# A change to a kernel

A Trainium2 kernel in raw Bass for eight cores. Each change is traced through the code before it is run; then its result is given, and at the end why.

## The inputs

The reference program's inputs, by name, type and shape, before any split over the cores:

~~~text
L0_attn_x: float32 [8, 2048, 1024]
L0_attn_Wq: float32 [1024, 1024]
L0_attn_Wk: float32 [1024, 1024]
L0_attn_Wv: float32 [1024, 1024]
L0_attn_Wo: float32 [1024, 1024]
L0_attn_gamma: float32 [1024]
L0_attn_beta: float32 [1024]
L0_attn_Wg1: float32 [1024, 64]
L0_attn_Wg2: float32 [64, 1024]
L0_ffn_W: float32 [1024, 1024]
L0_ffn_b: float32 [1024]
L0_ffn_lora_down: float32 [4, 100]
L0_ffn_lora_up: float32 [50, 4]
L0_ffn_down_aux: float32 [100, 1024]
L0_ffn_up_aux: float32 [1024, 50]
~~~

## The kernel

This version passes the check below. Parts that the changes do not touch are left out, as marked.

~~~python
import numpy as np
import ml_dtypes
import concourse.bass as bass
import concourse.mybir as mybir
from concourse.bass_utils import run_bass_kernel_spmd
F32 = mybir.dt.float32
BF16 = mybir.dt.bfloat16
I32 = mybir.dt.int32
AF = mybir.ActivationFunctionType
ALU = mybir.AluOpType
T = 2048
E = 1024
H = 16
DH = 64
CH = 128
NCH = T // CH
NPAIR = H // 2
NTILE = T // 128
TB = 256
NB = T // TB
EPS = 1e-5
NRING = 8
WQ, WK, WV, WF, WO = range(5)
BF = np.dtype(ml_dtypes.bfloat16)
def A(ten, row0, col0, dims, rowcount=None):
    stride = ten.shape[1]
    if rowcount is None:
        rowcount = ten.shape[0] - row0
    return bass.AP(ten, row0 * stride + col0, [[stride, rowcount]] + list(dims))
def _build_slopes(n):
    def po2(m):
        start = 2.0 ** (-(2.0 ** (-(np.log2(m) - 3))))
        return [start * start ** i for i in range(m)]
    if np.log2(n).is_integer():
        return po2(n)
    closest = 2 ** int(np.floor(np.log2(n)))
    return po2(closest) + _build_slopes(2 * closest)[0::2][: n - closest]
# ... lines 38 to 64 left out
        maskt=maskt.astype(BF), lamqb=lamqb.astype(BF), lamkb=lamkb.astype(BF),
        lamcb=lamcb.astype(BF), identb=np.eye(128, dtype=BF))
def block_steps(b, fill):
    g, h, t = 2 * b, 2 * b + 1, 2 * b + 4
    n = len(fill)
    at = {i: [] for i in range(-1, n)}
    after_o = max(fill.index(("O", b - 1, 3)), 7)
    after_f = fill.index(("F", b, 3)) if ("F", b, 3) in fill else 0
    at[-1] += ([("t1", b)] if b >= 2 else []) + [("s", g, 0)]
    at[0] += [("s", g, 1), ("kt", g)]
    if b == 1:
        at[1] += [("nt", 1)]
        at[3] += [("gd", b, 0)]
        at[4] += [("gd", b, 1)]
    else:
        at[1] += [("gd", b, 0)]
        at[3] += [("gd", b, 1)]
    at[2] += [("qkv", g), ("sv", g), ("kvm", g), ("ost", g), ("kvd", g + 1)]
    if b == 1:
        at[2] += [("y", 1)]
        at[4] += [("xst", 6), ("xst", 7)]
        at[5] += [("xn", 6), ("xn", 7)]
    at[5] += [("no", g)]
    at[after_o] += [("nt", g), ("s", h, 0)]
    at[after_o + 1] += [("s", h, 1), ("kt", h), ("y", g)]
    at[after_o + 2] += [("qkv", h), ("sv", h), ("kvm", h), ("ost", h), ("kvd", h + 1)]
    last = min(max(after_o + 5, 13), n - 3)
    if t < NTILE:
        at[max(after_f + 1, 9)] += [("xt", t)]
        at[max(after_f + 2, 12)] += [("xt", t + 1)]
    at[last] += [("no", h)]
    if t + 2 < NTILE:
        at[last] += [("xst", t + 2), ("xst", t + 3)]
        at[last + 1] += [("xn", t + 2), ("xn", t + 3)]
    at[last + 1] += [("nt", h), ("qh", g + 2), ("qh", h + 2)]
    at[min(last + 3, n - 1)] += [("y", h)]
    s = list(at[-1])
    for i, u in enumerate(fill):
        s.append(u)
        s += at[i]
    return s
def four(kind, b):
    return [(kind, b, u) for u in range(4)]
def make_steps():
    s = [("ld", WQ, 0), ("ld", WQ, 1), ("xst", 0), ("ld", WQ, 2), ("xst", 1), ("xn", 0), ("xt", 0),
         ("ld", WQ, 3), ("xn", 1), ("xt", 1)]
    s += [("st", WQ, 0, 0), ("st", WQ, 1, 0), ("xst", 2), ("ld", WQ, 4), ("xn", 2),
          ("st", WQ, 2, 0), ("xst", 3), ("ld", WQ, 5), ("xt", 2), ("st", WQ, 3, 0), ("xn", 3),
          ("st", WQ, 4, 0), ("xt", 3), ("ld", WQ, 6), ("ld", WQ, 7), ("small",)]
    s += [("ld", w, k) for w in (WK, WF, WV) for k in range(8)]
    s += [("st", WQ, 5, 0), ("st", WQ, 0, 1), ("st", WQ, 1, 1), ("st", WQ, 2, 1), ("st", WQ, 6, 0),
          ("st", WQ, 3, 1), ("st", WQ, 4, 1), ("st", WQ, 7, 0), ("st", WQ, 5, 1), ("st", WQ, 6, 1),
          ("st", WQ, 7, 1)]
    s += [("st", WK, 0, 0), ("st", WK, 1, 0), ("lp",), ("st", WK, 2, 0), ("lu", 0), ("lu", 1),
          ("st", WK, 3, 0), ("t1", 0), ("st", WK, 4, 0), ("t1", 1), ("st", WK, 5, 0), ("gd", 0, 0),
          ("st", WK, 6, 0), ("gd", 0, 1), ("st", WK, 7, 0)]
    for u in range(4):
        s += [("K", 1, u), ("st", WF, 2 * u, 0), ("st", WF, 2 * u + 1, 0)]
    for u in range(2):
        s += [("F", 1, u)] + [("st", WV, 4 * u + k, 0) for k in range(4)]
    s += [("ld", WO, k) for k in range(6)] + [("qh", 0), ("kvd", 0), ("qh", 1), ("ld", WO, 6),
                                              ("ld", WO, 7)]
    s += [("s", 0, 0), ("V", 1, 0), ("s", 0, 1), ("kt", 0), ("V", 1, 1), ("qkv", 0),
          ("sv", 0), ("kvm", 0), ("ost", 0), ("kvd", 1), ("V", 1, 2), ("s", 1, 0), ("F", 1, 2),
          ("xst", 4), ("xst", 5), ("V", 1, 3), ("s", 1, 1), ("kt", 1), ("F", 1, 3), ("no", 0),
          ("xn", 4), ("xn", 5), ("nt", 0), ("xt", 4), ("qkv", 1), ("sv", 1), ("kvm", 1), ("ost", 1),
          ("kvd", 2), ("qh", 2), ("qh", 3), ("xt", 5), ("y", 0), ("no", 1)]
    s += block_steps(1, four("Q", 2) + four("K", 2) + four("O", 0) + four("V", 2))
    for b in range(2, NB - 2):
        s += block_steps(b, four("O", b - 1) + four("F", b) + four("Q", b + 1) + four("K", b + 1)
                         + four("V", b + 1))
    b = NB - 2
    s += block_steps(b, four("O", b - 1) + four("Q", b + 1) + four("K", b + 1) + four("V", b + 1))
    b = NB - 1
    g, h = 2 * b, 2 * b + 1
    s += [("t1", b), ("s", g, 0), ("F", b - 1, 0), ("s", g, 1), ("kt", g), ("F", b - 1, 1),
          ("gd", b, 0), ("qkv", g), ("sv", g), ("kvm", g), ("ost", g), ("F", b - 1, 2), ("gd", b, 1),
          ("s", h, 0), ("F", b - 1, 3), ("s", h, 1), ("O", b - 1, 0), ("no", g), ("O", b - 1, 1),
          ("qkv", h), ("sv", h), ("ost", h), ("O", b - 1, 2), ("nt", g), ("O", b - 1, 3), ("F", b, 0),
          ("y", g), ("no", h), ("F", b, 1), ("F", b, 2), ("nt", h), ("F", b, 3), ("y", h),
          ("OL", 0, 0), ("OL", 0, 1), ("OL", 1, 0), ("OL", 1, 1)]
    return s
def build():
    nc = bass.Bass("TRN2", target_bir_lowering=False)
    dx = nc.dram_tensor("x", [T, E], F32, kind="ExternalInput").ap()
    dxt = nc.dram_tensor("xt", [NB * 128, 2048], F32, kind="ExternalInput").ap()
    dws = [nc.dram_tensor(n, [E, E], F32, kind="ExternalInput").ap()
           for n in ("wq", "wk", "wv", "wt", "wo")]
    dwg1 = nc.dram_tensor("wg1", [128, 512], F32, kind="ExternalInput").ap()
    dwg2 = nc.dram_tensor("wg2", [128, 512], F32, kind="ExternalInput").ap()
    dcol = nc.dram_tensor("cols", [128, 24], F32, kind="ExternalInput").ap()
    dldown = nc.dram_tensor("ldownt", [100, 4], F32, kind="ExternalInput").ap()
    dlup = nc.dram_tensor("lup", [50, 4], F32, kind="ExternalInput").ap()
    ddaux = nc.dram_tensor("daux", [100, E], F32, kind="ExternalInput").ap()
    duaux = nc.dram_tensor("uauxt", [50, E], F32, kind="ExternalInput").ap()
    dmaskt = nc.dram_tensor("maskt", [128, H * CH], BF16, kind="ExternalInput").ap()
    dlamqb = nc.dram_tensor("lamqb", [128, 1024], BF16, kind="ExternalInput").ap()
    dlamkb = nc.dram_tensor("lamkb", [128, 1024], BF16, kind="ExternalInput").ap()
    dlamcb = nc.dram_tensor("lamcb", [128, 512], BF16, kind="ExternalInput").ap()
    didb = nc.dram_tensor("identb", [128, 128], BF16, kind="ExternalInput").ap()
    dy = nc.dram_tensor("y", [NB * 128, 2048], F32, kind="ExternalOutput").ap()
    cur = 16768
    off = {}
    def mk(name, shape, dt, at=None):
        nonlocal cur
        size = shape[1] * (2 if dt == BF16 else 4)
        if at is None:
            cur = (cur + 63) // 64 * 64
            at = cur
            cur += size
        off[name] = at
        return nc.alloc_sbuf_tensor_at(name, shape, dt, offset=at)
    WS = [mk(n, [128, 8192], BF16) for n in ("WQ", "WK", "WV", "WF", "WO")]
    WG1 = mk("WG1", [128, 1024], BF16)
    WG2 = mk("WG2", [128, 512], BF16)
    RING = [mk(f"RING{i}", [128, 1024], F32) for i in range(NRING)]
    XN = [mk(f"XN{i}", [128, 1024], BF16) for i in range(2)]
    XNT = [mk(f"XNT{i}", [128, 2048], BF16) for i in range(2)]
    QT = [mk(f"QT{i}", [128, 2048], BF16) for i in range(2)]
    KT = [mk(f"KT{i}", [128, 2048], BF16) for i in range(2)]
    VO = [mk(f"VO{i}", [128, 2048], BF16) for i in range(2)]
    G = [mk(f"G{i}", [128, 2048], BF16) for i in range(2)]
    TH = mk("TH", [128, 2048], F32)
    UN = mk("UN", [128, 1024], BF16)
    YT = mk("YT", [128, 2048], BF16)
    SAB = mk("SAB", [128, 2048], BF16)
    QH = [mk(f"QH{i}", [128, 1024], BF16) for i in range(2)]
    KTM = mk("KTM", [128, 1024], BF16)
    KVS = [mk(f"KVS{i}", [128, 512], BF16) for i in range(2)]
    KVD = mk("KVD", [128, 512], BF16)
    ON = mk("ON", [128, 1024], BF16)
    SG = [mk(f"SG{i}", [128, 512], F32) for i in range(2)]
    MASKT = mk("MASKT", [128, 2048], BF16)
    LAMQB = mk("LAMQB", [128, 1024], BF16)
    LAMKB = mk("LAMKB", [128, 1024], BF16)
    LAMCB = mk("LAMCB", [128, 512], BF16)
    IDB = mk("IDB", [128, 128], BF16)
    WARM = mk("WARM", [128, 1], BF16)
# ... lines 203 to 205 left out
    COLS = mk("COLS", [128, 24], F32)
    HALF = mk("HALF", [128, 16], F32)
    BSX = [mk(f"BSX{i}", [128, 12], F32) for i in range(2)]
    BSO = [mk(f"BSO{i}", [128, 12], F32) for i in range(2)]
    MVX = [mk(f"MVX{i}", [128, 2], F32) for i in range(2)]
    RSX = [mk(f"RSX{i}", [128, 1], F32) for i in range(2)]
    MVO = [mk(f"MVO{i}", [128, 2], F32) for i in range(2)]
    RSO = [mk(f"RSO{i}", [128, 2], F32) for i in range(2)]
    VEX = [mk(f"VEX{i}", [128, 1], F32) for i in range(2)]
    VEO = [mk(f"VEO{i}", [128, 1], F32) for i in range(2)]
    EXPO = mk("EXPO", [128, 1], F32)
    LUPB = mk("LUPB", [50, 64], BF16)
    LDB = mk("LDB", [100, 64], BF16)
    assert cur <= 229344, f"sbuf over budget: {cur}"
    DAUXB = mk("DAUXB", [100, 1024], BF16, at=off["SAB"])
    UAUXB = mk("UAUXB", [50, 1024], BF16, at=off["SAB"] + 2048)
    PR = [nc.alloc_psum_tensor(f"pr{i}", [128, 512], F32) for i in range(4)]
    PS = nc.alloc_psum_tensor("ps", [128, 1024], F32)
    PO = nc.alloc_psum_tensor("po", [128, 1024], F32)
    BANK = [PR[0][:], PR[1][:], PS[:, 0:512], PS[:, 512:1024],
            PR[2][:], PR[3][:], PO[:, 0:512], PO[:, 512:1024]]
    def sem(name):
        return nc.alloc_semaphore(name)
# ... lines 229 to 247 left out
    s_xte = sem("xnt_stored")
    s_w = {(w, k): sem(f"w{w}_{k}_loaded") for w in range(5) for k in range(8)}
    s_kv0 = sem("kv_zeroed")
    s_u = sem("unit_summed")
    s_ua = sem("unit_stored_act")
    s_ud = sem("unit_stored_dve")
    s_qh = sem("qh_scaled")
    s_s = sem("scores_summed")
    s_mk = sem("scores_masked")
# ... lines 257 to 264 left out
    s_no = sem("o_normed")
    s_un = sem("o_affine")
    s_y = sem("y_ready")
    s_res = sem("residual_added")
    s_fin = sem("last_residual_added")
    STEPS = make_steps()
    LOADS = [("x", t) for t in range(6)]
    for b in range(NB):
        LOADS += [("r", b, 0), ("r", b, 1)]
        if 2 * b + 7 < NTILE:
            LOADS += [("x", 2 * b + 6), ("x", 2 * b + 7)]
    RPOS = {e: n for n, e in enumerate(LOADS)}
    def loaded(e):
        return s_ring[RPOS[e] % NRING], 16 * (RPOS[e] // NRING + 1)
    def slot(e):
        return RING[RPOS[e] % NRING]
    TURNS = []
    for st in STEPS:
        if st[0] in ("Q", "K", "V", "F", "O", "OL", "lp", "lu", "t1", "xt", "kt", "nt", "kvm"):
            TURNS.append(st)
        elif st[0] == "gd":
            TURNS += [st + (0,), st + (1,)]
    TURN = {u: n for n, u in enumerate(TURNS)}
    OTHER = {"xt": s_xte, "kt": s_ktm, "nt": s_un, "kvm": s_kv}
    STREAM = {}
    for st in STEPS:
        if st[0] == "st" and st[2] == 7:
            STREAM[st] = [("st", "QKVF"[st[1]], st[3], u) for u in range(4)]
    SUM, EMPTIED = {}, {}
    na, nd, nu = 0, 0, 0
    for st in STEPS:
        for u in STREAM.get(st, [st + (0,), st + (1,)] if st[0] == "gd" else [st]):
            if u[0] in OTHER:
                EMPTIED[u] = (OTHER[u[0]], u[1] + 1 + (u == ("nt", NCH - 1)))
            elif u in TURN or st in STREAM:
                nu += 1
                SUM[u] = nu
                if u[0] in ("O", "OL"):
                    nd += 1
                    EMPTIED[u] = (s_ud, nd)
                else:
                    na += 1
                    EMPTIED[u] = (s_ua, na)
    def bank(u):
        return PR[TURN[u] % 4]
    def bank16(u):
        return PR[TURN[u] % 4][:].bitcast(BF16)
    def summed(u):
        return s_u, SUM[u]
    def bank_free(u):
        n = TURN[u]
        if n >= 8:
            return EMPTIED[TURNS[n - 4]]
        return EMPTIED[("st", "Q", n % 4 // 2, n % 2)]
    def stored(kind, b, u):
        return EMPTIED.get((kind, b, u)) or EMPTIED[("st", kind, b, u)]
    WLOADS = [(w, k) for w in (WQ, WK, WF, WV, WO) for k in range(8)]
    def stream_bank(w, b, u):
        return BANK[4 * b + u if w == WQ else (2, 3, 6, 7)[u]]
    def sp_program(sp):
        sp.dma_start(out=IDB[:], in_=didb).then_inc(s_id, 16)
        def store(b, h):
            sp.wait_ge(s_res, 4 * b + 2 * h + 2)
            n = RPOS[("r", b, h)]
            sp.dma_start(out=dy[b * 128:(b + 1) * 128, h * 1024:(h + 1) * 1024],
                         in_=RING[n % NRING][:]).then_inc(s_out[n % NRING], 16)
        nout = [0] * NRING
        for n, e in enumerate(LOADS):
            i = n % NRING
            if n >= NRING:
                old = LOADS[n - NRING]
                if old[0] == "x":
                    sp.wait_ge(s_xn, old[1] + 1)
                elif old[0] == "r":
                    store(old[1], old[2])
                    nout[i] += 1
                    sp.wait_ge(s_out[i], 16 * nout[i])
            if e[0] == "x":
                if e[1] in (2, 3, 4):
                    sp.wait_ge(s_w[{2: (WQ, 0), 3: (WQ, 2), 4: (WV, 6)}[e[1]]], 16)
                src = dx[e[1] * 128:(e[1] + 1) * 128, :]
            else:
                src = dxt[e[1] * 128:(e[1] + 1) * 128, e[2] * 1024:(e[2] + 1) * 1024]
            sp.dma_start(out=RING[i][:], in_=src).then_inc(s_ring[i], 16)
            if e == ("x", 3):
                sp.dma_start(out=COLS[:], in_=dcol).then_inc(s_cols, 16)
                sp.wait_ge(s_w[(WV, 2)], 16)
                for dst, src in ((LAMQB, dlamqb), (MASKT, dmaskt), (LAMKB, dlamkb), (LAMCB, dlamcb)):
                    sp.dma_start(out=dst[:], in_=src).then_inc(s_m, 16)
        for e in LOADS[-NRING:]:
            if e[0] == "r" and e[1] < NB - 1:
                store(e[1], e[2])
                nout[RPOS[e] % NRING] += 1
        b = NB - 1
        for c in range(2):
            for u in range(2):
                n = RPOS[("r", b, u)]
                if c == 0:
                    sp.wait_ge(s_res, 4 * b + u + 1)
                else:
                    sp.wait_ge(s_fin, u + 1)
                sp.dma_start(
                    out=bass.AP(dy.tensor, b * 128 * 2048 + u * 1024 + c * 128,
                                [[2048, 128], [256, 4], [1, 128]]),
                    in_=A(RING[n % NRING], 0, c * 128, [[256, 4], [1, 128]])).then_inc(s_last, 16)
        for i in range(NRING):
            if nout[i]:
                sp.wait_ge(s_out[i], 16 * nout[i])
        sp.wait_ge(s_last, 64)
    def dve_program(dve):
        nst = 0
        def mean_var(lo, hi, bst, mv):
            nonlocal nst
            dve.bn_stats(out=bst[:, 0:6], in_=lo)
            dve.bn_stats(out=bst[:, 6:12], in_=hi).then_inc(s_bst, 1)
            nst += 1
            dve.wait_ge(s_bst, nst)
            return dve.bn_aggr(out=mv[:], in_=bst[:])
        for st in STEPS:
            kind = st[0]
            if kind == "xst":
                t = st[1]
                src = slot(("x", t))
                dve.wait_ge(*loaded(("x", t)))
                if t >= 2:
                    dve.wait_ge(s_xmv, t - 1)
                    dve.wait_ge(s_xn, t - 1)
                mean_var(src[:, 0:512], src[:, 512:1024], BSX[t % 2], MVX[t % 2]).then_inc(s_xmv, 1)
            elif kind == "xn":
                t = st[1]
# ... lines 395 to 435 left out
            elif kind == "y":
                g = st[1]
                b, c = g // 2, g % 2
                dve.wait_ge(s_un, g + 1)
                dve.wait_ge(*EMPTIED[("gd", b, 1, 1)])
                if b >= 1 and c == 0:
                    dve.wait_ge(*summed(("O", b - 1, 3)))
# ... lines 443 to 461 left out
            elif kind == "OL":
                c, u = st[1], st[2]
                n = 4 * (NB - 1) + 2 * c + u
                dve.wait_ge(*summed(st))
                dve.wait_ge(*stored("F", NB - 1, 2 * u + 1))
                dve.wait_ge(s_res, n - 1)
                dve.tensor_tensor(out=SG[n % 2][:], in0=bank(st)[:],
                                  in1=A(G[(NB - 1) % 2], 0, u * 1024 + c * 128, [[256, 4], [1, 128]]),
                                  op=ALU.mult).then_inc(s_ud, 1)
                if c == 1:
                    dve.wait_ge(*EMPTIED[st])
                    dve.wait_ge(*loaded(("r", NB - 1, u)))
                    acc = A(slot(("r", NB - 1, u)), 0, c * 128, [[256, 4], [1, 128]])
                    dve.tensor_tensor(out=acc, in0=acc,
                                      in1=A(SG[n % 2], 0, 0, [[128, 4], [1, 128]]),
                                      op=ALU.add).then_inc(s_fin, 1)
    def act_program(act):
        act.wait_ge(s_id, 16)
        act.activation(out=WARM[:], in_=IDB[:, 0:1], func=AF.Silu)
        def ffn_out(b, u, psum, st):
            if b >= 2:
                act.wait_ge(*EMPTIED[("O", b - 2, u)])
            if b == 0 and u == 0:
                act.wait_ge(s_cols, 16)
            for i in range(2):
                oc = 2 * u + i
                ins = act.activation(out=G[b % 2][:, oc * 256:(oc + 1) * 256],
                                     in_=psum[:, i * 256:(i + 1) * 256],
                                     func=AF.Silu, bias=COLS[:, oc:oc + 1])
            ins.then_inc(s_ua, 1)
        for st in STEPS:
            kind = st[0]
            if kind == "xt":
                t = st[1]
                act.wait_ge(s_xt, t + 1)
                act.activation(out=A(XNT[t // 2 % 2], 0, t % 2 * 128, [[256, 8], [1, 128]]),
                               in_=bank16(st), func=AF.Copy).then_inc(s_xte, 1)
            elif kind == "st" and st[2] == 7:
                w, b = st[1], st[3]
                for u in range(4):
                    v = ("st", "QKVF"[w], b, u)
                    act.wait_ge(*summed(v))
                    if w == WF:
                        ffn_out(b, u, stream_bank(w, b, u), v)
                    else:
                        act.activation(out=(QT, KT, VO)[w][b][:, u * 512:(u + 1) * 512],
                                       in_=stream_bank(w, b, u), func=AF.Silu).then_inc(s_ua, 1)
            elif kind == "lp":
# ... lines 510 to 514 left out
            elif kind == "lu":
                act.wait_ge(*summed(st))
                act.activation(out=U4[64:128, st[1] * 512:(st[1] + 1) * 512],
                               in_=bank(st)[64:128, :], func=AF.Copy).then_inc(s_ua, 1)
            elif kind == "t1":
                b = st[1]
                act.wait_ge(*summed(st))
# ... lines 522 to 525 left out
                ins.then_inc(s_ua, 1)
            elif kind == "gd":
                b, d = st[1], st[2]
                if b >= 1 and d == 0:
                    act.wait_ge(s_y, 2 * b)
                for r in range(2):
                    act.wait_ge(*summed(st + (r,)))
                    act.activation(out=A(TH, 0, (4 * d + r) * 256, [[512, 2], [1, 256]]),
                                   in_=A(bank(st + (r,)), 0, 0, [[256, 2], [1, 256]]),
                                   func=AF.Tanh, scale=0.5).then_inc(s_ua, 1)
            elif kind in ("Q", "K"):
                b, u = st[1], st[2]
                act.wait_ge(*summed(st))
                if kind == "Q" and u == 0 and b >= 2:
                    act.wait_ge(s_qh, 2 * b - 2)
                dst = QT if kind == "Q" else KT
                act.activation(out=dst[b % 2][:, u * 512:(u + 1) * 512],
                               in_=bank(st)[:], func=AF.Silu).then_inc(s_ua, 1)
            elif kind == "V":
                b, u = st[1], st[2]
                act.wait_ge(*summed(st))
                act.activation(out=VO[b % 2][:, u * 512:(u + 1) * 512],
                               in_=bank(st)[:], func=AF.Silu).then_inc(s_ua, 1)
            elif kind == "F":
                b, u = st[1], st[2]
                act.wait_ge(*summed(st))
                ffn_out(b, u, bank(st)[:], st)
            elif kind == "no":
                g = st[1]
                act.wait_ge(s_onm, g + 1)
                if g >= 1:
                    act.wait_ge(s_nt, g)
                act.activation(out=ON[:], in_=A(PO, 0, 0, [[64, 8], [512, 2], [1, 64]]),
                               func=AF.Identity, bias=RSO[g % 2][:, 1:2],
                               scale=RSO[g % 2][:, 0:1]).then_inc(s_no, 1)
            elif kind == "nt":
                g = st[1]
                act.wait_ge(s_nt, g + 1)
# ... lines 564 to 567 left out
                for f in range(8):
                    ins = act.activation(out=UN[:, f * 128:(f + 1) * 128],
                                         in_=bank16(st)[:, f * 128:(f + 1) * 128],
                                         func=AF.Identity, bias=HALF[:, 8 + f:9 + f],
                                         scale=HALF[:, f:f + 1])
                    if g == NCH - 1 and f == 3:
                        ins.then_inc(s_un, 1)
                ins.then_inc(s_un, 1)
    def pe_program(pe):
        def transposes(st, src):
            for f in range(8):
                mm = pe.matmul(bank16(st)[:, f * 128:(f + 1) * 128], src(f), IDB[:],
                               start=(f == 0), stop=(f == 7), is_transpose=True)
            return mm
        def low_rank(b, u, bank0, bank1):
            for j in range(2):
                for r, out in ((0, bank0), (1, bank1)):
                    oc = 2 * (u + r) + j
                    pe.matmul(out[:, j * 256:(j + 1) * 256],
                              U4[64 + 32 * r:96 + 32 * r, oc * 128:(oc + 1) * 128],
                              D4[b % 2][64 + 32 * r:96 + 32 * r, :],
                              start=(j == 0), stop=False, tile_position=(64 + 32 * r, 0))
        for st in STEPS:
# ... lines 591 to 611 left out
            elif kind == "st":
                w, k, b = st[1], st[2], st[3]
                pe.wait_ge(s_w[(w, k)], 16)
                if k == 0 and w == WQ:
                    pe.wait_ge(s_xte, 2 * b + 2)
                for u in range(4):
                    if k == 0 and w == WK:
                        pe.wait_ge(*EMPTIED[("st", "Q", u // 2, 2 + u % 2)])
                    elif k == 0 and w != WQ:
                        pe.wait_ge(*EMPTIED[("st", "K" if w == WF else "F", 0, u)])
                    if k == 0 and w == WF and u % 2 == 0:
                        if u == 0:
                            pe.wait_ge(*EMPTIED[("t1", b)])
                        pe.wait_ge(*EMPTIED[("st", "K", 0, u + 1)])
                        low_rank(b, u, stream_bank(w, b, u), stream_bank(w, b, u + 1))
                    if w == WV:
                        c, n = u // 2, u % 2
                        mm = pe.matmul(stream_bank(w, b, u),
                                       XNT[b][:, k * 256 + c * 128:k * 256 + (c + 1) * 128],
                                       WS[w][:, k * 1024 + n * 512:k * 1024 + (n + 1) * 512],
                                       start=(k == 0), stop=(k == 7))
                    else:
                        for j in range(2):
                            oc = 2 * u + j
                            mm = pe.matmul(stream_bank(w, b, u)[:, j * 256:(j + 1) * 256],
                                           WS[w][:, k * 1024 + oc * 128:k * 1024 + (oc + 1) * 128],
                                           XNT[b][:, k * 256:(k + 1) * 256],
                                           start=(k == 0 and j == 0 and w != WF),
                                           stop=(k == 7 and j == 1))
                    if k == 7:
                        mm.then_inc(s_u, 1)
# ... lines 643 to 655 left out
            elif kind == "t1":
                b = st[1]
                pe.wait_ge(*bank_free(st))
                pe.wait_ge(s_xte, 2 * b + 2)
                if b == 0:
                    pe.wait_ge(*EMPTIED[("lp",)])
                for k in range(8):
                    mm = pe.matmul(bank(st)[:, 0:256], WG1[:, k * 128:(k + 1) * 128],
                                   XNT[b % 2][:, k * 256:(k + 1) * 256],
                                   start=(k == 0), stop=(k == 7))
                mm.then_inc(s_u, 1)
            elif kind == "gd":
                b, d = st[1], st[2]
                u0, u1 = st + (0,), st + (1,)
                pe.wait_ge(*bank_free(u0))
                pe.wait_ge(*bank_free(u1))
                pe.wait_ge(*EMPTIED[("t1", b)])
                for i in range(2):
                    m0 = pe.matmul(bank(u0)[:, i * 256:(i + 1) * 256],
# ... lines 675 to 679 left out
                                   start=(i == 0), stop=(i == 1), tile_position=(64, 0))
                m0.then_inc(s_u, 1)
                m1.then_inc(s_u, 1)
            elif kind in ("Q", "K", "F", "O"):
                b, u = st[1], st[2]
                w = {"Q": WQ, "K": WK, "F": WF, "O": WO}[kind]
                src = YT if kind == "O" else XNT[b % 2]
                pe.wait_ge(*bank_free(st))
                if kind == "F" and u % 2 == 0:
                    if u == 0:
                        pe.wait_ge(*EMPTIED[("t1", b)])
                    pe.wait_ge(*bank_free((kind, b, u + 1)))
                    low_rank(b, u, bank(st), bank((kind, b, u + 1)))
                if kind == "O" and b == 0 and u == 0:
                    for k in range(8):
                        pe.wait_ge(s_w[(WO, k)], 16)
                if kind == "O" and u == 0:
                    pe.wait_ge(s_y, 2 * b + 2)
                if kind == "Q" and u == 0:
                    pe.wait_ge(s_xte, 2 * b + 2)
                for j in range(2):
                    oc = 2 * u + j
                    for k in range(8):
                        mm = pe.matmul(bank(st)[:, j * 256:(j + 1) * 256],
                                       WS[w][:, k * 1024 + oc * 128:k * 1024 + (oc + 1) * 128],
                                       src[:, k * 256:(k + 1) * 256],
                                       start=(j == 0 and k == 0 and kind != "F"),
                                       stop=(j == 1 and k == 7))
                mm.then_inc(s_u, 1)
            elif kind == "V":
                b, u = st[1], st[2]
                c, n = u // 2, u % 2
                pe.wait_ge(*bank_free(st))
                for k in range(8):
                    mm = pe.matmul(bank(st)[:],
                                   XNT[b % 2][:, k * 256 + c * 128:k * 256 + (c + 1) * 128],
                                   WS[WV][:, k * 1024 + n * 512:k * 1024 + (n + 1) * 512],
                                   start=(k == 0), stop=(k == 7))
                mm.then_inc(s_u, 1)
            elif kind == "OL":
                c, u = st[1], st[2]
                pe.wait_ge(*bank_free(st))
                for k in range(8):
                    if k % 4 == 0:
                        pe.wait_ge(s_y, 2 * (NB - 1) + c + 1 + c * (k // 4))
                    for j in range(4):
                        oc = 4 * u + j
                        mm = pe.matmul(bank(st)[:, j * 128:(j + 1) * 128],
                                       WS[WO][:, k * 1024 + oc * 128:k * 1024 + (oc + 1) * 128],
                                       YT[:, k * 256 + c * 128:k * 256 + (c + 1) * 128],
                                       start=(j == 0 and k == 0), stop=(j == 3 and k == 7))
                mm.then_inc(s_u, 1)
            elif kind == "s":
# ... lines 733 to 735 left out
                pe.wait_ge(*stored("K", b, 2 * w + 1))
                if g == 0 and w == 0:
                    pe.wait_ge(*EMPTIED[("st", "V", 0, 1)])
                else:
                    pe.wait_ge(s_mk, 2 * g + w)
                for i in range(4):
                    col = (4 * w + i) * 256 + c * 128
                    for r in range(2):
                        mm = pe.matmul(PS[:, r * 512 + i * 128:r * 512 + (i + 1) * 128],
                                       KT[b % 2][r * 64:(r + 1) * 64, col:col + 128],
                                       QT[b % 2][r * 64:(r + 1) * 64, col:col + 128],
                                       start=(i == 0), stop=(i == 3), tile_position=(64 * r, 0))
                mm.then_inc(s_s, 1)
            elif kind == "qkv":
                g = st[1]
                pe.wait_ge(s_qh, g + 1)
                if g == 0:
                    pe.wait_ge(s_kv0, 1)
                    pe.wait_ge(*EMPTIED[("st", "V", 0, 3)])
                else:
                    pe.wait_ge(s_kv, g)
                    pe.wait_ge(s_no, g)
                for p in range(8):
                    for r in range(2):
                        pe.matmul(PO[:, r * 512 + p * 64:r * 512 + (p + 1) * 64],
                                  QH[g % 2][r * 64:(r + 1) * 64, p * 128:(p + 1) * 128],
                                  KVS[g % 2][r * 64:(r + 1) * 64, p * 64:(p + 1) * 64],
                                  start=(p == 0), stop=False, tile_position=(64 * r, 0))
            elif kind == "sv":
                g = st[1]
                b, c = g // 2, g % 2
                pe.wait_ge(s_mk, 2 * g + 2)
                pe.wait_ge(*stored("V", b, 2 * c + 1))
                for p in range(8):
                    for r in range(2):
                        col = (p // 4) * 1024 + r * 512 + (p % 4) * 128
                        mm = pe.matmul(PO[:, r * 512 + p * 64:r * 512 + (p + 1) * 64],
                                       SAB[:, col:col + 128],
                                       VO[b % 2][:, c * 1024 + (2 * p + r) * 64:
                                                 c * 1024 + (2 * p + r + 1) * 64],
                                       start=False, stop=(p == 7))
                mm.then_inc(s_o, 1)
            elif kind == "kvm":
                g = st[1]
                b, c = g // 2, g % 2
# ... lines 781 to 790 left out
    def pool_program(pool):
# ... lines 792 to 796 left out
        for st in STEPS:
            kind = st[0]
            if kind == "ld":
# ... lines 800 to 803 left out
                if n >= 6:
                    pool.wait_ge(s_w[WLOADS[n - 6]], 16)
                pool.dma_start(out=WS[w][:, k * 1024:(k + 1) * 1024],
                               in_=dws[w][k * 128:(k + 1) * 128, :]).then_inc(s_w[(w, k)], 16)
            elif kind == "small":
                pool.wait_ge(s_zero, 2)
# ... lines 810 to 815 left out
                for i in range(2):
                    pool.dma_start(out=LDB[:, 32 * i:32 * i + 4], in_=dldown).then_inc(s_c, 16)
                    pool.dma_start(out=LUPB[:, 32 * i:32 * i + 4], in_=dlup).then_inc(s_c, 16)
            elif kind == "xst":
                t = st[1]
                pool.wait_ge(s_xmv, t + 1)
# ... lines 822 to 826 left out
                pool.tensor_tensor(out=RSX[t % 2][:], in0=VEX[t % 2][:], in1=EXPO[:],
                                   op=ALU.pow).then_inc(s_xrs, 1)
            elif kind == "ost":
                g = st[1]
                pool.wait_ge(s_omv, g + 1)
# ... lines 832 to 842 left out
            elif kind == "qh" and st[1] < NCH:
                g = st[1]
                b, c = g // 2, g % 2
                pool.wait_ge(*stored("Q", b, 3))
                if g == 0:
                    pool.wait_ge(s_m, 4 * 16)
                if g >= 2:
                    pool.wait_ge(s_o, g - 1)
                pool.tensor_tensor(out=A(QH[g % 2], 0, 0, [[128, 8], [1, 128]]),
                                   in0=A(QT[b % 2], 0, c * 128, [[256, 8], [1, 128]]),
                                   in1=A(LAMQB, 0, 0, [[128, 8], [1, 128]]),
                                   op=ALU.mult).then_inc(s_qh, 1)
            elif kind == "kvd" and st[1] < NCH - 1:
                g = st[1]
                if g == 0:
                    pool.wait_ge(s_kv0, 1)
                else:
                    pool.wait_ge(s_kv, g)
                pool.tensor_tensor(out=KVD[:], in0=KVS[g % 2][:], in1=LAMCB[:],
                                   op=ALU.mult).then_inc(s_kvd, 1)
            elif kind == "O":
# ... lines 864 to 869 left out
                pool.tensor_tensor(out=acc, in0=acc, in1=SG[n % 2][:],
                                   op=ALU.add).then_inc(s_res, 1)
            elif kind == "OL" and st[1] == 0:
                c, u = st[1], st[2]
                n = 4 * (NB - 1) + 2 * c + u
                e = ("r", NB - 1, u)
                pool.wait_ge(*EMPTIED[st])
                pool.wait_ge(*loaded(e))
# ... lines 878 to 887 left out
_NC_CACHE = {}
# ... lines 889 to 897 left out
    def cont(a):
        return np.ascontiguousarray(a, dtype=f32)
# ... lines 900 to 917 left out
    xt = np.ascontiguousarray(
        xs.reshape(8, NB, TB, 8, 128).transpose(0, 1, 4, 3, 2).reshape(8, NB * 128, 2048))
# ... lines 920 to 925 left out
~~~

## The check

Each version is built for the chip and then run in the instruction-level simulator with its race detector on. The run must end, and the outputs must be finite and agree with the reference within bounds. A version can fail by a data race, a semaphore race, a deadlock, NaN or inf, wrong values, a read of memory that it has not written, or a refusal by the build. The simulator fills memory that was never written with NaN and refuses most reads of bytes that still belong to an earlier tile.

## Change 1, to the kernel above

~~~diff
--- before.py
+++ after.py
@@ -19,7 +19,7 @@
 TB = 256
 NB = T // TB
 EPS = 1e-5
-NRING = 8
+NRING = 6
 WQ, WK, WV, WF, WO = range(5)
 BF = np.dtype(ml_dtypes.bfloat16)
 def A(ten, row0, col0, dims, rowcount=None):
@@ -68,36 +68,33 @@
     g, h, t = 2 * b, 2 * b + 1, 2 * b + 4
     n = len(fill)
     at = {i: [] for i in range(-1, n)}
-    after_o = max(fill.index(("O", b - 1, 3)), 7)
-    after_f = fill.index(("F", b, 3)) if ("F", b, 3) in fill else 0
-    at[-1] += ([("t1", b)] if b >= 2 else []) + [("s", g, 0)]
+    at[-1] += [("t1", b + 1), ("s", g, 0)]
     at[0] += [("s", g, 1), ("kt", g)]
-    if b == 1:
-        at[1] += [("nt", 1)]
+    if b <= 2:
+        at[1] += [("nt", g - 1)]
+        at[2] += [("qkv", g), ("sv", g), ("kvm", g), ("ost", g), ("kvd", g + 1), ("y", g - 1)]
         at[3] += [("gd", b, 0)]
         at[4] += [("gd", b, 1)]
     else:
         at[1] += [("gd", b, 0)]
-        at[3] += [("gd", b, 1)]
-    at[2] += [("qkv", g), ("sv", g), ("kvm", g), ("ost", g), ("kvd", g + 1)]
+        at[2] += [("qkv", g), ("sv", g), ("kvm", g), ("ost", g), ("kvd", g + 1), ("gd", b, 1)]
+    at[5] += [("no", g)]
+    at[7] += [("nt", g), ("s", h, 0)]
+    at[8] += [("s", h, 1), ("kt", h), ("y", g)]
+    at[9] += [("qkv", h), ("sv", h), ("kvm", h), ("ost", h), ("kvd", h + 1)]
+    if t < NTILE:
+        at[4] += [("xt", t)]
+        at[6] += [("xt", t + 1)]
+    if t + 2 < NTILE:
+        at[n - 2] += [("xst", t + 2), ("xst", t + 3)]
+        at[n - 1] += [("xn", t + 2), ("xn", t + 3)]
     if b == 1:
-        at[2] += [("y", 1)]
-        at[4] += [("xst", 6), ("xst", 7)]
-        at[5] += [("xn", 6), ("xn", 7)]
-    at[5] += [("no", g)]
-    at[after_o] += [("nt", g), ("s", h, 0)]
-    at[after_o + 1] += [("s", h, 1), ("kt", h), ("y", g)]
-    at[after_o + 2] += [("qkv", h), ("sv", h), ("kvm", h), ("ost", h), ("kvd", h + 1)]
-    last = min(max(after_o + 5, 13), n - 3)
-    if t < NTILE:
-        at[max(after_f + 1, 9)] += [("xt", t)]
-        at[max(after_f + 2, 12)] += [("xt", t + 1)]
-    at[last] += [("no", h)]
-    if t + 2 < NTILE:
-        at[last] += [("xst", t + 2), ("xst", t + 3)]
-        at[last + 1] += [("xn", t + 2), ("xn", t + 3)]
-    at[last + 1] += [("nt", h), ("qh", g + 2), ("qh", h + 2)]
-    at[min(last + 3, n - 1)] += [("y", h)]
+        at[n - 1] += [("no", h)]
+    else:
+        at[max(n - 5, 13)] += [("no", h)]
+        at[max(n - 4, 14)] += [("nt", h)]
+        at[max(n - 2, 15)] += [("y", h)]
+    at[n - 1] += [("qh", g + 2), ("qh", h + 2)]
     s = list(at[-1])
     for i, u in enumerate(fill):
         s.append(u)
@@ -107,37 +104,38 @@
     return [(kind, b, u) for u in range(4)]
 def make_steps():
     s = [("ld", WQ, 0), ("ld", WQ, 1), ("xst", 0), ("ld", WQ, 2), ("xst", 1), ("xn", 0), ("xt", 0),
-         ("ld", WQ, 3), ("xn", 1), ("xt", 1)]
-    s += [("st", WQ, 0, 0), ("st", WQ, 1, 0), ("xst", 2), ("ld", WQ, 4), ("xn", 2),
-          ("st", WQ, 2, 0), ("xst", 3), ("ld", WQ, 5), ("xt", 2), ("st", WQ, 3, 0), ("xn", 3),
-          ("st", WQ, 4, 0), ("xt", 3), ("ld", WQ, 6), ("ld", WQ, 7), ("small",)]
+         ("ld", WQ, 3), ("xn", 1), ("xt", 1)] + [("ld", WQ, k) for k in range(4, 8)]
+    s += [("st", WQ, 0, 0), ("st", WQ, 1, 0), ("xst", 2), ("xn", 2), ("small",), ("xst", 3), ("xn", 3)]
     s += [("ld", w, k) for w in (WK, WF, WV) for k in range(8)]
-    s += [("st", WQ, 5, 0), ("st", WQ, 0, 1), ("st", WQ, 1, 1), ("st", WQ, 2, 1), ("st", WQ, 6, 0),
-          ("st", WQ, 3, 1), ("st", WQ, 4, 1), ("st", WQ, 7, 0), ("st", WQ, 5, 1), ("st", WQ, 6, 1),
-          ("st", WQ, 7, 1)]
+    s += [("st", WQ, 2, 0), ("xt", 2), ("st", WQ, 3, 0), ("xt", 3), ("st", WQ, 4, 0), ("st", WQ, 0, 1),
+          ("st", WQ, 1, 1), ("st", WQ, 5, 0), ("st", WQ, 2, 1), ("st", WQ, 6, 0), ("st", WQ, 3, 1),
+          ("st", WQ, 4, 1), ("st", WQ, 7, 0), ("st", WQ, 5, 1), ("st", WQ, 6, 1), ("st", WQ, 7, 1)]
     s += [("st", WK, 0, 0), ("st", WK, 1, 0), ("lp",), ("st", WK, 2, 0), ("lu", 0), ("lu", 1),
           ("st", WK, 3, 0), ("t1", 0), ("st", WK, 4, 0), ("t1", 1), ("st", WK, 5, 0), ("gd", 0, 0),
           ("st", WK, 6, 0), ("gd", 0, 1), ("st", WK, 7, 0)]
     for u in range(4):
         s += [("K", 1, u), ("st", WF, 2 * u, 0), ("st", WF, 2 * u + 1, 0)]
-    for u in range(2):
-        s += [("F", 1, u)] + [("st", WV, 4 * u + k, 0) for k in range(4)]
+    s += [("xst", 4), ("xst", 5), ("xn", 4), ("xn", 5)]
+    for k, u in enumerate(four("F", 1) + four("Q", 2)):
+        s += [u, ("st", WV, k, 0)]
+        if k == 2:
+            s += [("xt", 4), ("xt", 5)]
     s += [("ld", WO, k) for k in range(6)] + [("qh", 0), ("kvd", 0), ("qh", 1), ("ld", WO, 6),
                                               ("ld", WO, 7)]
     s += [("s", 0, 0), ("V", 1, 0), ("s", 0, 1), ("kt", 0), ("V", 1, 1), ("qkv", 0),
-          ("sv", 0), ("kvm", 0), ("ost", 0), ("kvd", 1), ("V", 1, 2), ("s", 1, 0), ("F", 1, 2),
-          ("xst", 4), ("xst", 5), ("V", 1, 3), ("s", 1, 1), ("kt", 1), ("F", 1, 3), ("no", 0),
-          ("xn", 4), ("xn", 5), ("nt", 0), ("xt", 4), ("qkv", 1), ("sv", 1), ("kvm", 1), ("ost", 1),
-          ("kvd", 2), ("qh", 2), ("qh", 3), ("xt", 5), ("y", 0), ("no", 1)]
-    s += block_steps(1, four("Q", 2) + four("K", 2) + four("O", 0) + four("V", 2))
-    for b in range(2, NB - 2):
-        s += block_steps(b, four("O", b - 1) + four("F", b) + four("Q", b + 1) + four("K", b + 1)
+          ("sv", 0), ("kvm", 0), ("ost", 0), ("kvd", 1), ("V", 1, 2), ("s", 1, 0), ("V", 1, 3),
+          ("s", 1, 1), ("kt", 1), ("no", 0), ("K", 2, 0), ("nt", 0), ("K", 2, 1), ("qkv", 1), ("sv", 1),
+          ("kvm", 1), ("ost", 1), ("kvd", 2), ("K", 2, 2), ("xst", 6), ("xst", 7), ("y", 0), ("K", 2, 3),
+          ("no", 1), ("xn", 6), ("xn", 7), ("qh", 2), ("qh", 3)]
+    s += block_steps(1, four("V", 2) + four("O", 0) + four("F", 2))
+    for b in range(2, NB - 3):
+        s += block_steps(b, four("Q", b + 1) + four("O", b - 1) + four("K", b + 1) + four("F", b + 1)
                          + four("V", b + 1))
-    b = NB - 2
-    s += block_steps(b, four("O", b - 1) + four("Q", b + 1) + four("K", b + 1) + four("V", b + 1))
+    for b in range(NB - 3, NB - 1):
+        s += block_steps(b, four("Q", b + 1) + four("O", b - 1) + four("K", b + 1) + four("V", b + 1))
     b = NB - 1
     g, h = 2 * b, 2 * b + 1
-    s += [("t1", b), ("s", g, 0), ("F", b - 1, 0), ("s", g, 1), ("kt", g), ("F", b - 1, 1),
+    s += [("s", g, 0), ("F", b - 1, 0), ("s", g, 1), ("kt", g), ("F", b - 1, 1),
           ("gd", b, 0), ("qkv", g), ("sv", g), ("kvm", g), ("ost", g), ("F", b - 1, 2), ("gd", b, 1),
           ("s", h, 0), ("F", b - 1, 3), ("s", h, 1), ("O", b - 1, 0), ("no", g), ("O", b - 1, 1),
           ("qkv", h), ("sv", h), ("ost", h), ("O", b - 1, 2), ("nt", g), ("O", b - 1, 3), ("F", b, 0),
@@ -179,8 +177,8 @@
     WG2 = mk("WG2", [128, 512], BF16)
     RING = [mk(f"RING{i}", [128, 1024], F32) for i in range(NRING)]
     XN = [mk(f"XN{i}", [128, 1024], BF16) for i in range(2)]
-    XNT = [mk(f"XNT{i}", [128, 2048], BF16) for i in range(2)]
-    QT = [mk(f"QT{i}", [128, 2048], BF16) for i in range(2)]
+    XNT = [mk(f"XNT{i}", [128, 2048], BF16) for i in range(3)]
+    QT = [mk(f"QT{i}", [128, 2048], BF16) for i in range(3)]
     KT = [mk(f"KT{i}", [128, 2048], BF16) for i in range(2)]
     VO = [mk(f"VO{i}", [128, 2048], BF16) for i in range(2)]
     G = [mk(f"G{i}", [128, 2048], BF16) for i in range(2)]
@@ -268,11 +266,11 @@
     s_res = sem("residual_added")
     s_fin = sem("last_residual_added")
     STEPS = make_steps()
-    LOADS = [("x", t) for t in range(6)]
+    LOADS = [("x", t) for t in range(8)]
     for b in range(NB):
         LOADS += [("r", b, 0), ("r", b, 1)]
-        if 2 * b + 7 < NTILE:
-            LOADS += [("x", 2 * b + 6), ("x", 2 * b + 7)]
+        if 2 * b + 9 < NTILE:
+            LOADS += [("x", 2 * b + 8), ("x", 2 * b + 9)]
     RPOS = {e: n for n, e in enumerate(LOADS)}
     def loaded(e):
         return s_ring[RPOS[e] % NRING], 16 * (RPOS[e] // NRING + 1)
@@ -340,15 +338,18 @@
                     nout[i] += 1
                     sp.wait_ge(s_out[i], 16 * nout[i])
             if e[0] == "x":
-                if e[1] in (2, 3, 4):
-                    sp.wait_ge(s_w[{2: (WQ, 0), 3: (WQ, 2), 4: (WV, 6)}[e[1]]], 16)
+                if e[1] in (2, 3, 4, 6):
+                    sp.wait_ge(s_w[{2: (WQ, 0), 3: (WQ, 1), 4: (WF, 4), 6: (WV, 7)}[e[1]]], 16)
                 src = dx[e[1] * 128:(e[1] + 1) * 128, :]
             else:
+                if e == ("r", 0, 0):
+                    sp.wait_ge(s_w[(WO, 3)], 16)
                 src = dxt[e[1] * 128:(e[1] + 1) * 128, e[2] * 1024:(e[2] + 1) * 1024]
             sp.dma_start(out=RING[i][:], in_=src).then_inc(s_ring[i], 16)
             if e == ("x", 3):
                 sp.dma_start(out=COLS[:], in_=dcol).then_inc(s_cols, 16)
-                sp.wait_ge(s_w[(WV, 2)], 16)
+            if e == ("x", 5):
+                sp.wait_ge(s_w[(WV, 5)], 16)
                 for dst, src in ((LAMQB, dlamqb), (MASKT, dmaskt), (LAMKB, dlamkb), (LAMCB, dlamcb)):
                     sp.dma_start(out=dst[:], in_=src).then_inc(s_m, 16)
         for e in LOADS[-NRING:]:
@@ -494,7 +495,7 @@
             if kind == "xt":
                 t = st[1]
                 act.wait_ge(s_xt, t + 1)
-                act.activation(out=A(XNT[t // 2 % 2], 0, t % 2 * 128, [[256, 8], [1, 128]]),
+                act.activation(out=A(XNT[t // 2 % 3], 0, t % 2 * 128, [[256, 8], [1, 128]]),
                                in_=bank16(st), func=AF.Copy).then_inc(s_xte, 1)
             elif kind == "st" and st[2] == 7:
                 w, b = st[1], st[3]
@@ -536,10 +537,10 @@
             elif kind in ("Q", "K"):
                 b, u = st[1], st[2]
                 act.wait_ge(*summed(st))
-                if kind == "Q" and u == 0 and b >= 2:
-                    act.wait_ge(s_qh, 2 * b - 2)
-                dst = QT if kind == "Q" else KT
-                act.activation(out=dst[b % 2][:, u * 512:(u + 1) * 512],
+                if kind == "Q" and u == 0 and b >= 3:
+                    act.wait_ge(s_qh, 2 * b - 4)
+                dst = QT[b % 3] if kind == "Q" else KT[b % 2]
+                act.activation(out=dst[:, u * 512:(u + 1) * 512],
                                in_=bank(st)[:], func=AF.Silu).then_inc(s_ua, 1)
             elif kind == "V":
                 b, u = st[1], st[2]
@@ -661,7 +662,7 @@
                     pe.wait_ge(*EMPTIED[("lp",)])
                 for k in range(8):
                     mm = pe.matmul(bank(st)[:, 0:256], WG1[:, k * 128:(k + 1) * 128],
-                                   XNT[b % 2][:, k * 256:(k + 1) * 256],
+                                   XNT[b % 3][:, k * 256:(k + 1) * 256],
                                    start=(k == 0), stop=(k == 7))
                 mm.then_inc(s_u, 1)
             elif kind == "gd":
@@ -683,7 +684,7 @@
             elif kind in ("Q", "K", "F", "O"):
                 b, u = st[1], st[2]
                 w = {"Q": WQ, "K": WK, "F": WF, "O": WO}[kind]
-                src = YT if kind == "O" else XNT[b % 2]
+                src = YT if kind == "O" else XNT[b % 3]
                 pe.wait_ge(*bank_free(st))
                 if kind == "F" and u % 2 == 0:
                     if u == 0:
@@ -712,7 +713,7 @@
                 pe.wait_ge(*bank_free(st))
                 for k in range(8):
                     mm = pe.matmul(bank(st)[:],
-                                   XNT[b % 2][:, k * 256 + c * 128:k * 256 + (c + 1) * 128],
+                                   XNT[b % 3][:, k * 256 + c * 128:k * 256 + (c + 1) * 128],
                                    WS[WV][:, k * 1024 + n * 512:k * 1024 + (n + 1) * 512],
                                    start=(k == 0), stop=(k == 7))
                 mm.then_inc(s_u, 1)
@@ -743,7 +744,7 @@
                     for r in range(2):
                         mm = pe.matmul(PS[:, r * 512 + i * 128:r * 512 + (i + 1) * 128],
                                        KT[b % 2][r * 64:(r + 1) * 64, col:col + 128],
-                                       QT[b % 2][r * 64:(r + 1) * 64, col:col + 128],
+                                       QT[b % 3][r * 64:(r + 1) * 64, col:col + 128],
                                        start=(i == 0), stop=(i == 3), tile_position=(64 * r, 0))
                 mm.then_inc(s_s, 1)
             elif kind == "qkv":
@@ -849,7 +850,7 @@
                 if g >= 2:
                     pool.wait_ge(s_o, g - 1)
                 pool.tensor_tensor(out=A(QH[g % 2], 0, 0, [[128, 8], [1, 128]]),
-                                   in0=A(QT[b % 2], 0, c * 128, [[256, 8], [1, 128]]),
+                                   in0=A(QT[b % 3], 0, c * 128, [[256, 8], [1, 128]]),
                                    in1=A(LAMQB, 0, 0, [[128, 8], [1, 128]]),
                                    op=ALU.mult).then_inc(s_qh, 1)
             elif kind == "kvd" and st[1] < NCH - 1:
~~~

### Trace

1. Hunks in order.
- `NRING` 8 to 6: RING slots, `s_ring`, `s_out`.
- `block_steps`: new positions for t1, nt, y, gd, no, xt, xst, qh. t1 is now `("t1", b + 1)`.
- `make_steps`: new ramp and fill order. K(2), Q(2) and xt 4/5 move earlier, and the tail loses its t1.
- `XNT` and `QT` grow from two to three buffers.
- `LOADS`: x0..x7 first, then r pairs alternating with x(2b+8), x(2b+9).
- SP: changed waits on `s_w`. The four constant loads move behind x5.
- ACT, PE and Pool: `% 3` for XNT and QT, and the Q store waits `s_qh, 2 * b - 4`.

2. Space. Two ring slots of 4096 B leave (−8192). One XNT and one QT of 4096 B each arrive (+8192). The net is zero, and the semaphore count falls.

3. Ring. Can SP block on a store whose residual needs a later load? Positions: x0..x7 = 0..7, r0 = 8,9, x8,x9 = 10,11, r1 = 12,13, x10,x11 = 14,15, r2 = 16,17, x12,x13 = 18,19, r3 = 20,21, x14,x15 = 22,23, r4..r7 = 24..31.
- n=6 reuses slot 0 after `s_xn` 1; n=8 (r00) reuses slot 2 after `s_xn` 3; n=10 (x8) waits `s_xn` 5.
- n=14 (x10) replaces r00, so it waits `store(0, 0)`, meaning `s_res` 2 from O(0) in block 1. xst 10 stands at the end of block 2.
- n=18 (x12) needs O(1) in block 2, for xst 12 in block 3. n=22 (x14) needs O(2) in block 3, for xst 14 in block 4.
- n=26 (r50) replaces r30, which O(3) finishes in block 4. n=30 (r70) replaces r40, finished in block 5.
- The last six are r5, r6 and r7. The closing loop stores r5 and r6, and the final loop stores r7. r0..r4 were stored on reuse, so every output is written once.
Each needed event stands earlier in `STEPS` than its consumer, and `sp.wait_ge(s_out[i], 16 * nout[i])` keeps one store in flight per slot semaphore.

4. Early SP waits. x2 waits WQ0 and x3 waits WQ1. Pool issues WQ0..7 before xst 2. x4 waits WF4, the constants WV5, x6 WV7; all K, F and V loads precede Pool's xst 4. r00 waits WO3. Pool reaches WO after xst 4 and 5, which need only x4 and x5, ahead of r00 in SP. No cycle. qh 0 still waits `s_m, 4 * 16`.

5. XNT rotation. In block b, xt t=2b+4 and 2b+5 write XNT[(b+2)%3], replacing the data of b−1.
- Block 1: xt 6,7 write XNT[0]. Its readers are the b=0 streams and t1(0), all earlier on PE.
- Block 4: xt 12,13 write XNT[0], replacing block 3, whose Q, K, F and V ran in block 2.
- Block 5: xt 14,15 write XNT[1], replacing block 4. The tail's F(6) reads XNT[0], F(7) XNT[1]; block 6 writes none.
ACT waits `s_xt, t + 1`, posted by a transpose after those reads; the Trainium skill states that matmuls start and complete in program order. Streams use `XNT[b]` with b 0 or 1, agreeing with `% 3`. First reads: Q(2) waits `s_xte` 6, and xt 4,5 stand after F(1,2), before it.

6. QT rotation. Q(2) fills fresh QT[2]. Q(3), in block 2, replaces QT[0], read by s(0), s(1), qh 0 and qh 1. The wait is 2·3−4 = 2, exactly those qh. Q(7) waits 10, covering qh 8 and 9 of block 4, which shares QT[1]. The s reads finish on PE before `summed(st)`. Pool's `in0=A(QT[b % 2]` became `% 3`, as did the s operand.

7. Two-buffer tiles with earlier writers.
- KT: K(2) now precedes block 1. Its first unit stands after `("s", 1, 1), ("kt", 1)`, so the chunk 0 and 1 readers are issued before it on PE. In block b, K(b+1) replaces b−1, consumed in the previous block.
- VO: V(2) opens block 1, after sv 1 and kvm 1.
- G: F(b+1) replaces b−1. `act.wait_ge(*EMPTIED[("O", b - 2, u)])` names O(b−1,u), and each fill puts O before F. In the tail, F(6) and F(7) want O(4) and O(5), done in blocks 5 and 6.

8. D4 and t1. Does t1(b+1) erase a D4 still wanted? It writes parity b+1, replacing b−1. gd(b−1) ran in block b−1, and F(b−1) in block b−2 or earlier. gd(b) uses the other parity. At the end t1(7) replaces parity 1 of block 5; F(6) and gd(6) use parity 0. t1 occurs once for each of 0..7. Part of its ACT body is left out.

9. Turns and banks. `low_rank` also writes the bank of F(u+1), waiting `bank_free((kind, b, u + 1))`. If four turns separated the pair, that wait would name a turn not yet issued.
- F(1,2) to F(1,3): xt 4 and xt 5 lie between, distance 3. The wait names turn n−1, F(1,1). xt 4 and 5 use banks n+1 and n+2, not n+3. This holds.
- Block 1: F(2,0), kt 3, F(2,1): distance 2. F(2,2), F(2,3): distance 1.
- Blocks 2–4: indices 12..15 have no turn inside a pair. Tail: F(6,2), two gd turns, F(6,3): distance 3.
The first eight turns are xt 0..3, lp, lu 0, lu 1, t1 0, matching the special case in `bank_free`. xt 2,3 take PR2 and PR3 before any b=1 Q stream, while b=0 streams hold PR0 and PR1.

10. Does the moved order break the output chain?
- Block 1: nt 1 at index 1, y 1 at 2, gd(1,0) at 3, waiting `s_y` 2. O(0) at 4 waits `s_y` 2.
- Block 2: no 3 ends block 1, then nt 3, y 3, gd(2) waits `s_y` 4, O(1) waits 4. Block 3: y 5 closed block 2 at index 18, so gd(3) waits 6 safely.
- y g at index 8 follows O(b−1,3) at index 7, protecting YT. TH is rewritten only after both y of the previous block.
- Block 6: no 13, nt 13 and y 13 at 13, 14 and 15; the tail's gd(7) waits 14.
- no always precedes the next qkv, and nt g the next no.

11. QH and XN. qh(g+2) and qh(h+2) end block b after Q(b+1). qh 5 waits `s_o` 4, sv 3 at index 9 of block 1. xn 2 and xn 3 now precede xt 2 but need only XN from xt 0 and 1, already issued. xst 7 waits `s_xn` 6, given by xn 5. The xn body is left out; no xn stands before the transpose that frees its XN.

12. Streams. V stream pieces interleave with F(1) and Q(2) on PR, while V uses PS and PO, so banks stay apart. s(0,0) waits `("st", "V", 0, 1)` and qkv 0 waits `("st", "V", 0, 3)`. `SUM` and `EMPTIED` are recomputed from `STEPS`, which all engines follow.

13. Weighing. No fault was found in the printed lines. The riskiest access is the low-rank write into the bank of F(1,3), three turns ahead, closed by `pe.wait_ge(*bank_free((kind, b, u + 1)))`. Next is Q(3) over QT[0], closed by `act.wait_ge(s_qh, 2 * b - 4)`. The forecast is a pass, with what risk remains in the left-out lines.

Verdict before the run: it passes the check (chance of passing: 88 in 100).

### Result

The version passed the check.

## Why change 1 passed

A near version read memory that it had not written, or went out of bounds:

~~~text
RuntimeError: Attempt to read data for sbuf tensor QT2_63 (id: 26) accessed memory that's uninitialized
~~~

From that version to this one:

~~~diff
--- before.py
+++ after.py
@@ -538,8 +538,8 @@
                 b, u = st[1], st[2]
                 act.wait_ge(*summed(st))
-                if kind == "Q" and u == 0 and b >= 2:
-                    act.wait_ge(s_qh, 2 * b - 2)
-                dst = QT if kind == "Q" else KT
-                act.activation(out=dst[b % 2][:, u * 512:(u + 1) * 512],
+                if kind == "Q" and u == 0 and b >= 3:
+                    act.wait_ge(s_qh, 2 * b - 4)
+                dst = QT[b % 3] if kind == "Q" else KT[b % 2]
+                act.activation(out=dst[:, u * 512:(u + 1) * 512],
                                in_=bank(st)[:], func=AF.Silu).then_inc(s_ua, 1)
             elif kind == "V":
~~~

The easiest place to break was the move of `QT` to three buffers, because ACT's stores and two readers must agree on the index. ACT stores through `dst = QT[b % 3] if kind == "Q" else KT[b % 2]`; PE reads `QT[b % 3]` in `s`, and Pool reads `in0=A(QT[b % 2]` changed to `b % 3` in `qh`. Blocks 0 and 1 come from the stream store, which writes `(QT, KT, VO)[w][b]`, so `QT[2]` gets its first bytes from Q(2) alone.

The near version kept `dst[b % 2]`, so Q(2) went to `QT[0]` and `QT[2]` had no writer. Its message names `QT2`. The reader is likely `qh` 4, placed at the end of block 1, rather than `s` of chunk 4, which opens block 2; the message does not name it. The deciding rule is the checker's refusal of unwritten bytes, shown by the message, with the index taken from the code.

The old store also puts Q(2) over `QT[0]` without waiting for the `s` reads of chunks 0 and 1, which PE issues after Q(2); the near version's message does not report this. In the passing version, reuse of `QT[0]` by Q(3) waits `s_qh` 2·3−4 = 2, that is `qh` 0 and 1, and the `s` reads stand earlier on PE.

On a chip. No chip run of this version is shown, and a pass in the simulator leaves that open.

The trace in hindsight. The forecast was right. Step 6 decided it: "Q(2) fills fresh QT[2]", with the `s` and `qh` indices both checked as `% 3`. The near version broke the first of these: its readers used `% 3`, but its store kept `b % 2`, so Q(2) did not fill `QT[2]`. Step 13 ranked the low-rank write into the bank of F(1,3) above the QT store; its wait does name F(1,1), already issued. Step 12's "which all engines follow" is too wide: SP follows `LOADS`, not `STEPS`, and uses neither `SUM` nor `EMPTIED`, so nothing turned on it. Step 2's "semaphore count falls" rests on left-out declarations. Step 8 (the `t1` body) and step 11 (the `xn` body) rest partly on left-out lines; the pass settles these doubts for the simulator only.

To carry over. When a rotating buffer gains a slot, list every writer and reader of it and check that all use the new modulus, that the new slot is written before its first read, and that the reuse wait counts back by the new depth.
